# A change to a kernel

A Trainium2 kernel in raw Bass. Each change is traced through the code before it is run; then its result is given, and at the end why.

## The inputs

From the reference program:

~~~python
kernel_name = 'mk_adj_resnorm_d4_adj_r2_64a9f6'
~~~

The reference program's inputs, by name, type and shape:

~~~text
x: float32 [64, 128, 128]
adj: int32 [64, 128, 128]
nodemask: float32 [64, 128]
L0_gnn_W_fwd: float32 [128, 128]
L0_gnn_W_bwd: float32 [128, 128]
L0_gnn_W_loop: float32 [128, 128]
L0_gnn_Wg_fwd: float32 [128, 128]
L0_gnn_Wg_bwd: float32 [128, 128]
L0_gnn_Wg_loop: float32 [128, 128]
L0_gnn_b_fwd: float32 [39, 128]
L0_gnn_b_bwd: float32 [39, 128]
L0_gnn_b_loop: float32 [1, 128]
L0_gnn_bg_fwd: float32 [39, 128]
L0_gnn_bg_bwd: float32 [39, 128]
L0_gnn_bg_loop: float32 [1, 128]
L1_gnn_W: float32 [128, 128]
L1_gnn_a_1: float32 [128, 1]
L1_gnn_a_2: float32 [128, 1]
L1_gnn_a_12: float32 [128, 128]
L1_gnn_W_1: float32 [128, 128]
L1_gnn_W_2: float32 [128, 128]
L2_gnn_Wq: float32 [128, 128]
L2_gnn_bq: float32 [128]
L2_gnn_Wk: float32 [128, 128]
L2_gnn_bk: float32 [128]
L2_gnn_Wv: float32 [128, 128]
L2_gnn_bv: float32 [128]
L2_gnn_Wo: float32 [128, 128]
L2_gnn_bo: float32 [128]
L3_gnn_W: float32 [128, 128]
L3_gnn_a: float32 [32]
~~~

## The kernel

This version passes the check below. Parts that the changes do not touch are left out, as marked.

~~~python
from contextlib import ExitStack
import concourse.bass as bass
from concourse import mybir
F32 = mybir.dt.float32
BF16 = mybir.dt.bfloat16
I32 = mybir.dt.int32
ALU = mybir.AluOpType
ACT = mybir.ActivationFunctionType
AX = mybir.AxisListType
GRAPHS, N, D = 64, 128, 128
LAYERS = 4
G = 4
BATCHES = GRAPHS // G
W = G * D
HEADS = 8
HD = D // HEADS
HP = 32
HQ = 4
ALPHA = 0.2
EPS = 1e-5
MASKED = -1e30
LOWEST = -3e38
REL_LAST = 40
RELS = REL_LAST - 1
def need(eng, sem, value):
    if not isinstance(value, int) or value > 0:
        eng.wait_ge(sem, value)
def need_or(eng, sem, value, before, count):
    if isinstance(value, int) and value <= 0:
        eng.wait_ge(before, count)
    else:
        eng.wait_ge(sem, value)
SELECTOR_STEPS = (5, 7, 8, 9, 11, 12, 13, 17)
POOL_SET = 17
LEFT, ENTERED = (2, 4), 5
AHEAD, BEHIND = 4, 14
LAP, EARLY = 6, 2
def graph(t):
    return 0 <= t < GRAPHS
def real(b):
    return not isinstance(b, int) or 0 <= b < BATCHES
def every_batch(eng, body, before=False, after=0):
    for b in range(-1 if before else 0, BATCHES + after):
        body(b, b % 2, b // 2)
def later_layers(layer1, enter, layer2, layer3):
    for t in range(BATCHES + 1):
        layer1(t)
    enter()
    for t in range(1, ENTERED):
        layer2(t)
        if t in LEFT:
            layer1(BATCHES + 2 + LEFT.index(t))
    two_layers(layer2, layer3)
def two_layers(layer2, layer3):
    for t in range(ENTERED, GRAPHS):
        layer2(t)
    for t in range(GRAPHS + BEHIND):
        layer2(GRAPHS + t)
        layer3(t)
def build(nc, t, out):
    ctx = ExitStack()
    with ctx:
        def sb(name, shape, dt=F32):
            return ctx.enter_context(nc.sbuf_tensor(name, shape, dt))
        sems = {}
        def sem(name):
            if name not in sems:
                sems[name] = ctx.enter_context(nc.semaphore(name))
            return sems[name]
        def loaded(what, b):
            return (sem(f"{what}_loaded{b}"), 16) if b < BATCHES // 2 else (sem(f"loaded{b}"), 32)
        quad = ctx.enter_context(nc.psum_tensor("quad", [128, 2048], F32))
        pair = [quad[:, i * 1024:i * 1024 + 1024] for i in range(2)]
        pair += [ctx.enter_context(nc.psum_tensor(f"pair{i}", [128, 1024], F32))[:] for i in range(2, 4)]
        bank = [pair[i // 2][:, i % 2 * 512:i % 2 * 512 + 512] for i in range(8)]
        def cols(i, n=D):
            return slice(i * n, i * n + n)
        identf = sb("identf", [128, 128])
        identb = sb("identb", [128, 128], BF16)
# ... lines 80 to 84 left out
        NAT = ["L0_gnn_W_loop", "L0_gnn_Wg_loop", "L1_gnn_W", "L1_gnn_a_12", "L2_gnn_Wq", "L2_gnn_Wk",
# ... lines 86 to 120 left out
        X = sb("X", [128, GRAPHS * D])
# ... lines 122 to 154 left out
        P2 = [arena[:, cols(i, 2 * W)] for i in range(3)]
        pT2 = [arena[:, cols(3 + i, 2 * W)] for i in range(2)]
        kk = [arena[:, cols(5 + i, 2 * W)] for i in range(2)]
        on = [arena[:, cols(14 + i, W)] for i in range(2)]
# ... lines 159 to 163 left out
        rd3 = [sb(f"rd3{i}", [128, HEADS]) for i in range(2)]
        oT = [sb(f"oT{i}", [128, 2 * N]) for i in range(2)]
        eT = [sb(f"eT{s}", [128, W], BF16) for s in range(2)]
        ep = sb("ep", [128, G * 128], BF16)
        block = ctx.enter_context(nc.Block())
        def v3(ap, a):
            return ap.rearrange("p (a c) -> p a c", a=a)
        def x_of(b):
            return X[:, bass.ts(b, W)]
        def adj_of(b):
            return adj[:, bass.ts(b, W)]
        def heads_of(mask, b, g):
            return mask[:, bass.ts(G * b + g, N)].unsqueeze(1).broadcast_to([128, HQ, N])
        def terms_of(b):
            return mask1[:, bass.ts(b % 2, (G - 1) * HEADS * N)]
        def graphs_of(b):
            return terms_of(b).rearrange("p (h g c) -> p g h c", h=HEADS, g=G - 1)
        def y_of(L, b):
            return yb[(b + 2) % 4 if L == 3 else b % 2]
        def z_of(g, n):
            return bank[6 + g // 2][:, g % 2 * (D + 1):g % 2 * (D + 1) + n]
        def first_k(b):
            return bank[1] if b < 0 else bank[7]
        def first_q(b):
            return bank[2] if b < 0 else bank[7]
        def rows_of(t):
            return RING3[t % 5]
        def pv_bank(g):
            return bank[6] if g < GRAPHS - 1 else bank[4]
        def proj(t):
            return bank[0] if t < 0 else bank[5] if t == 0 else bank[6]
        def out_bank(b):
            return bank[5] if b == BATCHES - 2 else bank[6]
        prep = []
        def add(dst, lhsT, rhs=None, after=-1):
            prep.append((dst, lhsT, rhs, after))
            return len(prep) - 1
        add(hg_w["loop"][:, 0:D], nat["L0_gnn_W_loop"])
        p = add(gT["loop"][:], nat["L0_gnn_Wg_loop"])
        add(hg_w["loop"][:, D:2 * D], nat["L0_gnn_W_loop"], gT["loop"][:], p)
        first = len(prep)
        w1_at = add(w1T[:], nat["L1_gnn_W"], center[:])
        a12_at = add(a12T[:], nat["L1_gnn_a_12"])
        for half in range(2):
            add(w12c[:, cols(half)], center[:], w12[:, cols(half)])
        a12w_at = add(a12w[:], a12T[:], w1T[:], a12_at)
        oT_at = add(oT_w[:], nat["L2_gnn_Wo"])
        add(qT_w[:], nat["L2_gnn_Wq"])
        add(kT_w[:], nat["L2_gnn_Wk"])
        add(bil[:, 0:D - 1], w1T[:], a12w[:, 0:D - 1], a12w_at)
        add(bil[:, D - 1:D], w1T[:], a_cols[:, 1:2], w1_at)
        add(vT_w[:], nat["L2_gnn_Wv"])
# ... lines 216 to 223 left out
        def prep_bank(i):
            return bank[(1, 2, 6, 7)[i % 4]]
        def prep_copies(eng, copy, steps):
            for i in steps:
                dst = prep[i][0]
                eng.wait_ge(sem("prep_mm"), i + 1)
                copy(dst, prep_bank(i)[:, 0:dst.shape[-1]]).then_inc(sem("prep"), 1)
        def prep_pe(pe, steps):
            for i in steps:
                dst, lhsT, rhs, after = prep[i]
                need(pe, sem("prep"), max(after + 1, i - 3))
                o = prep_bank(i)[:, 0:dst.shape[-1]]
                if rhs is None:
                    last = nc.tensor.transpose(o, lhsT, identf[:])
                else:
                    last = nc.tensor.matmul(o, lhsT, rhs, start=True, stop=True)
                last.then_inc(sem("prep_mm"), 1)
            pe.wait_ge(sem("prep"), steps[-1] + 1)
# ... lines 242 to 249 left out
        STEPS = GRAPHS * (RELS + 1)
        def read_flag(eng):
            eng.wait_ge(sem("flag_set"), 1)
            return eng.value_load(flag[0:1, 0:1], min_val=0, max_val=1)
        def if_general(eng, value, body):
            with eng.If(value > 0):
                eng.wait_ge(sem("L0_norm_done"), BATCHES)
                body(eng)
                eng.wait_ge(sem("G_again"), 16 * BATCHES)
        def general_steps(eng, step, bias=None):
            step(0, 0, True, 0)
            with eng.Fori(1, GRAPHS) as g:
                step(g, g, True, 0)
            with eng.Fori(0, RELS) as r:
                if bias:
                    bias(r)
                with eng.Fori(0, GRAPHS) as g:
                    step(GRAPHS * (r + 1) + g, g, False, r)
        def general_sync(sp, value):
            def body(sp):
                def bias(r):
                    sp.wait_ge(sem("G_hg"), GRAPHS * (r + 1))
                    for i, n in enumerate(("b_fwd", "bg_fwd", "b_bwd", "bg_bwd")):
                        src = t[f"L0_gnn_{n}"][bass.ds(r, 1), :].rearrange("a d -> (a d)").partition_broadcast(128)
                        sp.dma_start(gbias[:, cols(i)], src).then_inc(sem("G_bias"), 16)
                def load(i, g, loop, r):
                    need(sp, sem("G_sum"), i)
                    sp.dma_start(gx, t["x"][bass.ds(g, 1)].rearrange("g n d -> (g n) d")).then_inc(sem("G_x"), 16)
                    sp.dma_start(ga, t["adj"][bass.ds(g, 1)].rearrange("g n d -> (g n) d")).then_inc(sem("G_adj"), 16)
                general_steps(sp, load, bias)
                def again(g):
                    sp.wait_ge(sem("G_sum"), STEPS)
                    need(sp, sem("G_y"), g)
                    sp.dma_start(gx, t["x"][bass.ds(g, 1)].rearrange("g n d -> (g n) d")).then_inc(sem("G_x"), 16)
                    sp.wait_ge(sem("G_norm"), g + 1)
                    sp.dma_start(X[:, bass.ts(g, D)], xg[:]).then_inc(sem("G_kept"), 16)
# ... lines 286 to 292 left out
        def find_flag(dve):
            dve.wait_ge(sem("top_mm"), 1)
            nc.vector.tensor_reduce(toprow[:], bank[0][0:1, 0:128], AX.X, ALU.max).then_inc(sem("top_set"), 1)
            dve.wait_ge(sem("top_set"), 2)
            nc.vector.tensor_scalar(flag[:], toprow[:], 1.0, None, ALU.is_ge).then_inc(sem("flag_set"), 1)
# ... lines 298 to 302 left out
                def bias(r):
                    dve.wait_ge(sem("G_onehot"), GRAPHS * (r + 1))
                    dve.wait_ge(sem("G_bias"), 64 * (r + 1))
                    nc.vector.tensor_scalar(rel[:], rel[:], 1.0, None, ALU.add).then_inc(sem("G_rel"), 1)
# ... lines 307 to 349 left out
        def masks_of_heads(dve):
            dve.wait_ge(sem("params"), sems["n_params"])
            dve.wait_ge(sem("pool_ready"), 1)
            nc.vector.tensor_reduce(evenodd[:], headmask[:].rearrange("p (a b) -> p b a", b=2), AX.X, ALU.add)\
              .then_inc(sem("kmask_set"), 1)
            dve.wait_ge(sem("kmask_set"), 1)
            nc.vector.tensor_scalar(bk2[:], evenodd[:], qk_bias[:, 1:2], None, ALU.mult).then_inc(sem("kmask_set"), 1)
# ... lines 357 to 369 left out
        def general_act(act, value):
            def body(act):
                prep_copies(act, nc.scalar.copy, range(usual, len(prep)))
                def step(i, g, loop, r):
                    act.wait_ge(sem("G_hg"), i + 1)
                    gate = v3(ghg, 4)[:, 1:(2 if loop else 4):2, :]
                    nc.scalar.activation(gate, gate, ACT.Sigmoid).then_inc(sem("G_gate"), 1)
                general_steps(act, step)
            if_general(act, value, body)
# ... lines 379 to 402 left out
            def body(pool):
                def norm(g):
                    need(pool, sem("G_kept"), 16 * g)
                    pool.wait_ge(sem("G_stats"), g + 1)
                    nc.gpsimd.tensor_tensor(gln[:, 2:3], gln[:, 1:2], neghalf[:, 0:1], ALU.pow)
                    pool.drain()
                    nc.gpsimd.tensor_scalar(xg[:], yb[0][:, 0:D], gln[:, 0:1], gln[:, 2:3], ALU.add, ALU.mult)\
                      .then_inc(sem("G_norm"), 1)
                norm(0)
                with pool.Fori(1, GRAPHS) as g:
                    norm(g)
            if_general(pool, value, body)
        @block.sync
        def _(sp):
# ... lines 417 to 427 left out
            def terms(b):
                sp.wait_ge(sem("L3_eT"), b + 1)
                need(sp, sem("L3_s_mm"), G * (b - 1))
                for part in range(3):
                    row = 32 * part + 2 * HEADS
                    sp.dma_start(terms_of(b)[row:row + 1, :].rearrange("p (h c) -> p h c", h=HEADS),
                                 eT[b % 2][32 * part:32 * part + HEADS, D:]).then_inc(sem("L3_terms"), 16)
# ... lines 435 to 446 left out
            sp.wait_ge(sem("stored"), 16 * (BATCHES + 1))
        def norm_pow(pool, L, b, s, turn):
            pool.wait_ge(sem(f"L{L}_stats_done"), b + 1)
            nc.gpsimd.tensor_tensor(ln[s][:, G:2 * G], ln[s][:, G:2 * G], neghalf[:], ALU.pow)\
              .then_inc(sem("rstd"), 1)
            pool.wait_ge(sem("rstd"), BATCHES * L + b + 1)
        def norm_scale(L, b, s, graphs):
            for g in graphs:
                last = nc.gpsimd.tensor_scalar(x_of(b)[:, cols(g)], y_of(L, b)[:, cols(g)], ln[s][:, g:g + 1],
                                               ln[s][:, G + g:G + g + 1], ALU.add, ALU.mult)
            if g == G - 1:
                last.then_inc(sem(f"L{L}_norm_done"), 1)
        def norm_pool(pool, L, b, s, turn):
            norm_pow(pool, L, b, s, turn)
            norm_scale(L, b, s, range(G))
        def y_slot_free(dve, L, b):
            if L == 3:
                if b in (2, 3):
                    dve.wait_ge(sem("L2_norm_done"), BATCHES - 3 + b)
                need(dve, sem("L3_norm_done"), b - 3)
            elif b < 2:
                if L > 0:
                    dve.wait_ge(sem(f"L{L - 1}_norm_done"), BATCHES - 1 + b)
            else:
                dve.wait_ge(sem(f"L{L}_norm_done"), b - 1)
        def stats_nodes(dve, L, b, s, graphs):
            dve.wait_ge(sem(f"L{L}_y_done"), b + 1)
            for g in graphs:
                nc.vector.bn_stats(bn[s][:, cols(g, 6)], y_of(L, b)[:, cols(g)])
        def stats_done(dve, L, s):
            dve.drain()
            for g in range(G):
                nc.vector.bn_aggr(mv[s][:, 3 * g:3 * g + 2], bn[s][:, cols(g, 6)])
            dve.drain()
            m = v3(mv[s][:], G)
            nc.vector.tensor_reduce(ln[s][:, 0:G], m[:, :, 0:1], AX.X, ALU.add, negate=True)
            nc.vector.tensor_reduce(ln[s][:, G:2 * G], m[:, :, 1:3], AX.X, ALU.add).then_inc(sem(f"L{L}_stats_done"), 1)
        def stats_dve(dve, L, b, s):
            stats_nodes(dve, L, b, s, range(G))
            stats_done(dve, L, s)
        @block.gpsimd
        def _(pool):
# ... lines 489 to 493 left out
            def select(out_, pattern, base, op=ALU.not_equal, fill=1.0, step=1):
                nonlocal steps
                nc.gpsimd.affine_select(out=out_, in_=out_, compare_op=op, fill=fill, base=base,
                                        pattern=pattern, channel_multiplier=step).then_inc(sem("pool_set"), 1)
                steps += 1
                pool.wait_ge(sem("pool_set"), steps)
# ... lines 500 to 517 left out
            nc.gpsimd.memset(ep[:].rearrange("p (g q c) -> p g q c", g=G, q=4)[:, :, 0:3, 2 * HEADS:3 * HEADS], 1.0)\
              .then_inc(sem("pool_ready"), 1)
            def layer0(b, s, turn):
                if b == BATCHES - 1:
                    value.append(read_flag(pool))
                norm_pool(pool, 0, b, s, turn)
            value = []
            every_batch(pool, layer0)
            general_pool(pool, value[0])
            def layer1(t):
# ... lines 528 to 540 left out
                if real(b):
                    norm_scale(1, b, b % 2, range(G))
            def residual(b):
                pool.wait_ge(sem("L1_elu"), b + 1)
                nc.gpsimd.tensor_tensor(yb[b % 2][:], elu[b % 2][:], x_of(b), ALU.add)\
                  .then_inc(sem("L1_y_done"), 1)
            def enter():
                norm_pool(pool, 1, BATCHES - 3, (BATCHES - 3) % 2, 0)
                layer2(0)
                residual(BATCHES - 2)
            def selectors(k):
# ... lines 552 to 559 left out
                elif k % 2:
                    select(v3(sel2[:], HEADS), [[-1, HEADS], [0, 128]], -32 * (k // 2 - 1))
                else:
                    select(v3(sel1[:], HEADS), [[-1, HEADS], [0, 128]], -32 * (k // 2 - 1) - HEADS)
            def layer2(t):
                if t in SELECTOR_STEPS:
                    selectors(SELECTOR_STEPS.index(t))
                if graph(t):
                    pool.wait_ge(sem("L2_max"), t + 1)
                    nc.gpsimd.tensor_tensor(v3(P2[t % 3], HEADS), v3(P2[t % 3], HEADS),
# ... lines 570 to 580 left out
                if j == 3 and real(b):
                    norm_pow(pool, 2, b, b % 2, b // 2)
                    norm_scale(2, b, b % 2, (0, 1))
                if j == 0 and real(b - 1):
                    norm_scale(2, b - 1, (b - 1) % 2, (2, 3))
            def last_graphs(k, end):
                b, s = BATCHES - 1, (BATCHES - 1) % 2
                rstd = ln[s][:, G:2 * G]
                pool.wait_ge(sem("last_stats"), end)
                nc.gpsimd.tensor_tensor(rstd[:, k:end], rstd[:, k:end], neghalf[:, k:end], ALU.pow).then_inc(sem("rstd"), 1)
                pool.wait_ge(sem("rstd"), LAYERS * BATCHES - 1 + (2 if k else 1))
                for i in range(k, end):
                    last = nc.gpsimd.tensor_scalar(x_of(b)[:, cols(i)], y_of(3, b)[:, cols(i)], ln[s][:, i:i + 1],
                                                   rstd[:, i:i + 1], ALU.add, ALU.mult)
                last.then_inc(sem("last_norm"), 1)
            def layer3(t):
                if graph(t - 1):
                    pool.wait_ge(sem("L3_max"), t)
                    p = rows_of(t - 1)
                    nc.gpsimd.tensor_tensor(v3(p, HEADS), v3(p, HEADS),
                                            nmx2[(t - 1) % 2][:].unsqueeze(2).broadcast_to([128, HEADS, N]), ALU.subtract)\
                      .then_inc(sem("L3_less_max"), 1)
                b, j = t // G, t % G
                if j == 0 and real(b - 2) and b - 2 < BATCHES - 1:
                    pool.wait_ge(sem("L3_on"), G * (b - 1))
                    y = y_of(3, b - 2)
                    nc.gpsimd.tensor_tensor(y[:], y[:], x_of(b - 2), ALU.add).then_inc(sem("L3_y_done"), 1)
                if j == 3 and real(b - 2) and b - 2 < BATCHES - 1:
                    norm_pow(pool, 3, b - 2, b % 2, b // 2)
                    norm_scale(3, b - 2, b % 2, (0, 1))
                if j == 0 and real(b - 3) and b - 3 < BATCHES - 1:
                    norm_scale(3, b - 3, (b - 3) % 2, (2, 3))
                if t == GRAPHS + 5:
                    last_graphs(0, G - 1)
                if t == GRAPHS + 6:
                    last_graphs(G - 1, G)
            later_layers(layer1, enter, layer2, layer3)
        @block.scalar
        def _(act):
            def row(ap, n):
                return ap.rearrange("a n -> (a n)").partition_broadcast(128) if len(ap.shape) == 2 else ap.partition_broadcast(128)
            def col(ap):
                return ap.rearrange("n a -> n a") if len(ap.shape) == 2 else ap.unsqueeze(1)
            act.dma_start(nat["L0_gnn_W_loop"], t["L0_gnn_W_loop"][:, :]).then_inc(sem("L0_params"), 16)
            act.dma_start(nat["L0_gnn_Wg_loop"], t["L0_gnn_Wg_loop"][:, :]).then_inc(sem("L0_params"), 16)
            act.wait_ge(sem("pool_set"), 1)
            for part in range(3):
                at = slice(32 * part, 32 * part + 1)
                for half, n in enumerate(("b_loop", "bg_loop")):
                    act.dma_start(bias_rest[at, cols(half)], t[f"L0_gnn_{n}"][:, :]).then_inc(sem("bias_loaded"), 16)
            nc.scalar.activation(act_warm[:], minus_one[:], ACT.Sigmoid)
            loads = [(nat[n], t[n][:, :]) for n in NAT[2:]]
            loads += [(a_cols[:, 0:1], col(t["L1_gnn_a_1"])), (a_cols[:, 1:2], col(t["L1_gnn_a_2"])),
                      (w12[:, 0:D], t["L1_gnn_W_1"][:, :]), (w12[:, D:2 * D], t["L1_gnn_W_2"][:, :]),
                      (qk_bias[:, 0:1], col(t["L2_gnn_bq"])), (qk_bias[:, 1:2], col(t["L2_gnn_bk"])),
                      (qk_bias[:, 3:4], col(t["L2_gnn_bv"])), (bo_row[:], row(t["L2_gnn_bo"], D)),
                      (a3_row[:], row(t["L3_gnn_a"], 2 * HD)),
                      (hg_bias[:, 0:D], row(t["L0_gnn_b_loop"], D)), (hg_bias[:, D:2 * D], row(t["L0_gnn_bg_loop"], D))]
            sems["n_params"] = 16 * len(loads)
            prep_copies(act, nc.scalar.copy, range(first))
            def layer0(b, s, turn):
                if real(b):
                    act.wait_ge(*loaded("adj", b))
# ... lines 644 to 646 left out
                if real(b + 1):
                    act.wait_ge(sem("L0_xT_mm"), b + 2)
                    need(act, sem("L0_hg_mm"), b)
                    nc.scalar.copy(xT[1 - s][:], bank[0]).then_inc(sem("L0_xT"), 1)
                if real(b):
                    act.wait_ge(sem("L0_hg_mm"), b + 1)
# ... lines 653 to 663 left out
            nc.scalar.mul(qk_bias[:, 2:3], qk_bias[:, 0:1], HD ** -0.5).then_inc(sem("bq_scaled"), 1)
            prep_copies(act, nc.scalar.copy, range(first, usual))
            general_act(act, read_flag(act))
            def exponential(b):
                act.wait_ge(sem("L1_less_max"), b + 1)
                need(act, sem("L1_pT_mm"), b - 1)
                nc.scalar.activation(e1[b % 2][:], lk[b % 2], ACT.Exp).then_inc(sem("L1_exp"), 1)
            def negative(b):
                act.wait_ge(sem("L1_z"), b + 1)
                need(act, sem("L1_y_done"), b - 1)
                nc.scalar.activation(elu[b % 2][:], z1[b % 2][:], ACT.Relu, bias=minus_one[:], scale=-1.0).then_inc(sem("L1_neg"), 1)
            def negative_exp(b):
                act.wait_ge(sem("L1_neg"), b + 1)
                nc.scalar.activation(elu[b % 2][:], elu[b % 2][:], ACT.Exp, scale=-1.0).then_inc(sem("L1_elu_exp"), 1)
            def transposed_out(b):
                act.wait_ge(sem("L1_pT_mm"), b + 1)
                need(act, sem("L1_z_mm"), b - 1)
                nc.scalar.copy(pT1[b % 2], bank[4]).then_inc(sem("L1_pT"), 1)
            def queries_in(b):
                act.wait_ge(sem("L2_xT_mm"), b + 1)
                if b == 0:
                    act.wait_ge(sem("L1_xw_mm"), BATCHES - 1)
                elif b == 1:
                    act.wait_ge(sem("L1_xw_mm"), BATCHES)
                else:
                    act.wait_ge(sem("L2_v_mm"), b - 1)
                nc.scalar.copy(xT[b % 2][:], proj(G * (b - 1))).then_inc(sem("L2_xT"), 1)
            def keys_out(b):
                act.wait_ge(sem("L2_k_mm"), b + 1)
                need(act, sem("L2_s_mm"), G * (b - 1))
                if b == 0:
                    act.wait_ge(sem("kmask_set"), 2)
                    act.wait_ge(sem("mask2_made"), BATCHES)
                k = kk[b % 2].rearrange("p (g e n) -> p e g n", g=G, e=2)
                for e in range(2):
                    last = nc.scalar.activation(k[:, e], v3(first_k(b - 1), G), ACT.Identity, bias=bk2[:, e:e + 1],
                                                scale=evenodd[:, e:e + 1])
                last.then_inc(sem("L2_k"), 1)
            def queries_out(b):
                act.wait_ge(sem("L2_q_mm"), b + 1)
                need(act, sem("L2_s_mm"), G * (b - 1))
                nc.scalar.activation(qT[b % 2], first_q(b - 1), ACT.Identity, bias=qk_bias[:, 2:3],
                                     scale=HD ** -0.5).then_inc(sem("L2_q"), 1)
            def enter():
                exponential(BATCHES - 1)
                keys_out(0)
                queries_out(0)
                transposed_out(BATCHES - 1)
                negative(BATCHES - 2)
                negative_exp(BATCHES - 2)
                layer2(0)
            def layer1(t):
# ... lines 716 to 721 left out
                if real(b):
                    exponential(b)
                b = t - 3
                if real(b):
# ... lines 726 to 731 left out
                if real(t):
                    act.wait_ge(sem("L1_xT_mm"), t + 1)
                    need(act, sem("L1_xw_mm"), t - 1)
                    if t == 0:
                        act.wait_ge(sem("ones_row"), 2)
                    nc.scalar.copy(xT[t % 2][0:D - 1, :], bank[0][0:D - 1, :]).then_inc(sem("L1_xT"), 1)
                if t == BATCHES:
                    queries_in(0)
# ... lines 740 to 746 left out
                if real(b):
# ... lines 748 to 751 left out
                    for i in range(2):
                        nc.scalar.copy(v3(y2x[s][:], G)[:, 2 * i:2 * i + 2, 0:D], v3(bank[3 + 2 * i], 2)[:, :, cols(1)])
                    for i in range(2):
                        last = nc.scalar.activation(v3(xw1[s][:, cols(i, 2 * D)], 2), v3(bank[3 + 2 * i], 2)[:, :, cols(0)],
                                                    ACT.Identity, bias=minus_one[:])
                    last.then_inc(sem("L1_xw"), 1)
            def slope(t):
                if graph(t):
                    act.wait_ge(sem("L3_s_mm"), t + 1)
                    need(act, sem("L3_max"), t - 1)
                    nc.scalar.activation(t3[t % 2], pair[t % 2], ACT.Relu, scale=ALPHA - 1.0).then_inc(sem("L3_scaled"), 1)
            def layer2(t):
                b, j = t // G, t % G
# ... lines 765 to 768 left out
                if t in (GRAPHS - 3, GRAPHS + 1):
                    first = t - GRAPHS + 3 >> 2
                    act.wait_ge(sem("L3_xT_mm"), first + 1)
                    nc.scalar.copy(xT[first][:], bank[6]).then_inc(sem("L3_xT"), 1)
                if t == GRAPHS - 1:
                    act.wait_ge(sem("L3_eT_mm"), 1)
                    nc.scalar.copy(eT[0][:], bank[7].bitcast(BF16)[:, 0:W]).then_inc(sem("L3_eT"), 1)
                if t == GRAPHS:
                    act.wait_ge(sem("L3_v_mm"), 1)
                    act.wait_ge(sem("L2_pv_mm"), GRAPHS - G)
                    nc.scalar.copy(vx[0][:].rearrange("p (a c) -> p a c", c=HP)[:, :, 0:HD],
                                   v3(bank[7], G * HEADS)).then_inc(sem("L3_v"), 1)
                if j == 1 and real(b):
                    act.wait_ge(sem("L2_v_mm"), b + 1)
                    need(act, sem("L2_pv_mm"), G * (b - 1))
                    nc.scalar.copy(vx[b % 2][:].rearrange("p (a c) -> p a c", c=HP)[:, :, 0:HD],
                                   v3(bank[7], G * HEADS)).then_inc(sem("L2_v"), 1)
                if j == 2 and real(b + 1):
                    keys_out(b + 1)
                if j == 3 and real(b + 1):
                    queries_out(b + 1)
                if graph(t - 3):
                    act.wait_ge(sem("L2_pv_mm"), t - 2)
                    need(act, sem("L2_out_mm"), t - 4)
                    nc.scalar.copy(oT[(t - 3) % 2][:], pv_bank(t - 3)[:, 0:2 * N]).then_inc(sem("L2_oT"), 1)
                if graph(t - 1):
                    act.wait_ge(sem("L2_less_max"), t)
                    p = P2[(t - 1) % 3]
                    nc.scalar.activation(p, p, ACT.Exp).then_inc(sem("L2_exp"), 1)
                if graph(t - 2):
                    act.wait_ge(sem("L2_pT_mm"), t - 1)
                    need(act, sem("L2_pv_mm"), t - 3)
                    nc.scalar.copy(pT2[t % 2], pair[2]).then_inc(sem("L2_pT"), 1)
            def values_out(b):
                act.wait_ge(sem("L3_v_mm"), b + 1)
                need(act, sem("L3_pv_mm"), G * (b - 1))
                nc.scalar.copy(vx[b % 2][:].rearrange("p (a c) -> p a c", c=HP)[:, :, 0:HD],
                               v3(bank[6], G * HEADS)).then_inc(sem("L3_v"), 1)
            def layer3(t):
                g = t - 5
                if graph(g):
                    act.wait_ge(sem("L3_pT_mm"), g + 1)
                    need(act, sem("L3_pv_mm"), g - 1)
                    nc.scalar.copy(pT2[g % 2], pair[2]).then_inc(sem("L3_pT"), 1)
                b, k = (t + AHEAD - 1) // G, (t + AHEAD - 1) % G
                if real(b) and b > 0:
                    if k == 0 and b > 1:
                        act.wait_ge(sem("L3_xT_mm"), b + 1)
                        need(act, sem("L3_v_mm"), b - 1)
                        nc.scalar.copy(xT[b % 2][:], bank[6]).then_inc(sem("L3_xT"), 1)
                if t == 4:
                    values_out(1)
                if t >= EARLY:
                    slope(t)
                if graph(g):
                    act.wait_ge(sem("L3_pv_mm"), g + 1)
                    need(act, sem("L3_out_mm"), g - 1)
                    nc.scalar.copy(oT[g % 2][:], bank[7][:, 0:2 * N]).then_inc(sem("L3_oT"), 1)
                if graph(t - 3):
                    act.wait_ge(sem("L3_less_max"), t - 2)
                    p = rows_of(t - 3)
                    nc.scalar.activation(p, p, ACT.Exp).then_inc(sem("L3_exp"), 1)
            later_layers(layer1, enter, layer2, layer3)
        def split_e(dve, b, o):
            e = v3(o[:, 0:G * 2 * HEADS], G)
            dve.wait_ge(sem("L3_e_mm"), b + 1)
            need(dve, sem("L3_eT_mm"), b)
            for part in range(3):
                at = v3(ep[:], G)[:, :, 32 * part:32 * part + 2 * HEADS]
                need(dve, sem("L3_split"), 5 * b + 2 * part)
                nc.vector.tensor_copy(at, e).then_inc(sem("L3_split"), 1)
                if part < 2:
                    dve.wait_ge(sem("L3_split"), 5 * b + 2 * part + 1)
                    nc.vector.tensor_tensor(e, e, at, ALU.subtract).then_inc(sem("L3_split"), 1)
        @block.vector
        def _(dve):
            for s in range(2):
                nc.vector.memset(v3(mv[s][:], G)[:, :, 2:3], EPS)
            nc.vector.memset(bias3[:], 0.0).then_inc(sem("dve_set"), 1)
            for s in range(2):
                nc.vector.memset(vx[s][:], 0.0).then_inc(sem("dve_set"), 1)
            dve.wait_ge(sem("dve_set"), 3)
            for s in range(2):
                nc.vector.memset(vx[s][:].rearrange("p (a c) -> p a c", c=HP)[:, :, HD:HD + 1], 1.0)
            dve.wait_ge(sem("dve_set"), 1)
            dve.wait_ge(sem("bias_loaded"), 96)
            for part in range(3):
# ... lines 856 to 862 left out
                if part < 2:
                    dve.wait_ge(sem("bias_split"), 2 * part + 2)
            def layer0(b, s, turn):
                if real(b):
                    dve.wait_ge(*loaded("adj", b))
# ... lines 868 to 916 left out
            def elu_sum(b):
                s = b % 2
                dve.wait_ge(sem("L1_elu_exp"), b + 1)
                nc.vector.scalar_tensor_tensor(elu[s][:], z1[s][:], -1.0, elu[s][:], ALU.max, ALU.add)\
                  .then_inc(sem("L1_elu"), 1)
            def normalised(b):
                s = b % 2
                dve.wait_ge(sem("L1_z_mm"), b + 1)
                nc.vector.reciprocal(rd1[s][:].rearrange("p (i g) -> p i g", i=2), v3(pair[3], 2)[:, :, D:2 * D + 2:D + 1])\
                  .then_inc(sem("L1_rden"), 1)
                dve.wait_ge(sem("L1_rden"), b + 1)
                for g in range(G):
                    last = nc.vector.scalar_tensor_tensor(z1[s][:, cols(g)], z_of(g, D), rd1[s][:, g:g + 1],
                                                          xw1[s][:, cols(g)], ALU.mult, ALU.add)
                last.then_inc(sem("L1_z"), 1)
            def enter():
                stats_dve(dve, 1, BATCHES - 3, (BATCHES - 3) % 2)
                layer2(0)
                elu_sum(BATCHES - 2)
                normalised(BATCHES - 1)
            def terms_out(b):
                dve.wait_ge(sem("L3_eT_mm"), b + 1)
                need(dve, sem("L3_s_mm"), G * (b - 1))
                nc.vector.tensor_copy(eT[b % 2][:], bank[6].bitcast(BF16)[:, 0:W]).then_inc(sem("L3_eT"), 1)
            def leaky_max(t):
                if graph(t):
                    p = rows_of(t)
                    if 2 <= t <= 4:
                        dve.wait_ge(sem("L2_pT_mm"), GRAPHS - 4 + t)
# ... lines 946 to 948 left out
                    need(dve, sem("L3_pT_mm"), t - 4)
                    need(dve, sem("L3_less_max"), t - 1)
                    for h in range(HEADS):
                        last = nc.vector.tensor_tensor_reduce(p[:, cols(h)], pair[t % 2][:, cols(h)], t3[t % 2][:, cols(h)],
                                                              1.0, LOWEST, ALU.add, ALU.max, nmx2[t % 2][:, h:h + 1])
                    last.then_inc(sem("L3_max"), 1)
            def layer2(t):
                b, j = t // G, t % G
# ... lines 957 to 996 left out
                if j == (1 if last else 3) and real(b - 2):
                    dve.wait_ge(sem("L2_o_mm"), b - 1)
                    dve.wait_ge(sem("L2_x_bo"), b - 1)
                    y_slot_free(dve, 2, b - 2)
                    nc.vector.tensor_tensor(yb[b % 2][:], out_bank(b - 2), x_of(b - 2), ALU.add).then_inc(sem("L2_y_done"), 1)
            def last_graphs(k):
                b, s = BATCHES - 1, (BATCHES - 1) % 2
                y, m = y_of(3, b)[:, cols(k)], mv[s][:, 3 * k:3 * k + 3]
                if k == 0:
                    dve.wait_ge(sem("L3_norm_done"), BATCHES - 2)
                dve.wait_ge(sem("L3_on"), GRAPHS - G + k + 1)
                nc.vector.tensor_tensor(y, y, x_of(b)[:, cols(k)], ALU.add).then_inc(sem("last_y"), 1)
                dve.wait_ge(sem("last_y"), k + 1)
                nc.vector.bn_stats(bn[s][:, cols(k, 6)], y)
                dve.drain()
                nc.vector.bn_aggr(m[:, 0:2], bn[s][:, cols(k, 6)])
                dve.drain()
                nc.vector.tensor_reduce(ln[s][:, k:k + 1], m[:, 0:1], AX.X, ALU.add, negate=True)
                nc.vector.tensor_reduce(ln[s][:, G + k:G + k + 1], m[:, 1:3], AX.X, ALU.add).then_inc(sem("last_stats"), 1)
            def layer3(t):
                g = t - 6
                o = bank[7][:, 2 * N:4 * N].rearrange("p (h c) -> p h c", h=HEADS)
                if graph(g):
                    if g % G == 0:
                        y_slot_free(dve, 3, g // G)
                    dve.wait_ge(sem("L3_out_mm"), g + 1)
                    nc.vector.reciprocal(rd3[g % 2][:], o[:, :, HD]).then_inc(sem("L3_rden"), 1)
                    dve.wait_ge(sem("L3_rden"), g + 1)
                    nc.vector.tensor_tensor(v3(y_of(3, g // G)[:, cols(g % G)], HEADS), o[:, :, 0:HD],
                                            rd3[g % 2][:].unsqueeze(2).broadcast_to([128, HEADS, HD]), ALU.mult)\
                      .then_inc(sem("L3_on"), 1)
                b, k = (t + AHEAD - 1) // G, (t + AHEAD - 1) % G
                if k == 2 and real(b) and b > 1:
                    terms_out(b)
                b, j = t // G, t % G
                if t > EARLY:
                    leaky_max(t - 1)
                b, k = (t + AHEAD - 1) // G, (t + AHEAD - 1) % G
                if k == 3 and real(b) and b > 1:
                    dve.wait_ge(sem("L3_v_mm"), b + 1)
                    need(dve, sem("L3_pv_mm"), G * (b - 1))
                    nc.vector.tensor_copy(vx[b % 2][:].rearrange("p (a c) -> p a c", c=HP)[:, :, 0:HD],
                                          v3(bank[6], G * HEADS)).then_inc(sem("L3_v"), 1)
                if k == 1 and real(b) and b > 1:
                    split_e(dve, b, bank[6])
                b = t // G
                if j == 3 and real(b - 2) and b - 2 < BATCHES - 1:
                    stats_done(dve, 3, b % 2)
                if graph(g) and g >= GRAPHS - G:
                    last_graphs(g - GRAPHS + G)
                if j in (1, 2) and real(b - 2) and b - 2 < BATCHES - 1:
                    stats_nodes(dve, 3, b - 2, b % 2, (2 * j - 2, 2 * j - 1))
            later_layers(layer1, enter, layer2, layer3)
        @block.tensor
        def _(pe):
# ... lines 1052 to 1055 left out
            def transposes(dst, src, n):
                for i in range(n):
                    last = nc.tensor.transpose(dst[:, cols(i)], src[:, cols(i)], identf[:])
                return last
            def layer0(b, s, turn):
                if real(b + 1):
                    pe.wait_ge(*loaded("x", b + 1))
# ... lines 1063 to 1130 left out
            def turn_p(b):
                pe.wait_ge(sem("L1_exp"), b + 1)
                need(pe, sem("L1_pT"), b)
                transposes(bank[4], e1[b % 2], G).then_inc(sem("L1_pT_mm"), 1)
            def aggregate(b):
                pe.wait_ge(sem("L1_pT"), b + 1)
                pe.wait_ge(sem("L1_xw"), b + 1)
                need(pe, sem("L1_z"), b)
                for g in range(G):
                    last = mm(z_of(g, D + 1), pT1[b % 2][:, cols(g)], y2x[b % 2][:, cols(g, D + 1)], start=True, stop=True)
                last.then_inc(sem("L1_z_mm"), 1)
            def enter():
                turn_p(BATCHES - 1)
                pe.wait_ge(sem("L1_xw"), BATCHES)
                layer2(0)
                aggregate(BATCHES - 1)
            def scores(t):
                b, j = t // G, t % G
                if not graph(t):
                    return
                if j == 0:
                    pe.wait_ge(sem("L3_eT"), b + 1)
                if t == 0:
                    pe.wait_ge(sem("pool_set"), POOL_SET)
                if t < 2:
                    pe.wait_ge(sem("L2_masked"), GRAPHS)
                need(pe, sem("L3_max"), t - 1)
                for i in range(2):
                    o = bank[2 * (t % 2) + i]
                    mm(o, identb[:], heads_of(mask2, b, j), start=True, stop=False)
                    if j == 1 and i == 0:
                        pe.wait_ge(sem("L3_terms"), 32 * (G - 1) + 16 * 3 * (b + 1))
                    if j:
                        last = mm(o, eT[b % 2][:, cols(j)], graphs_of(b)[:, j - 1, HQ * i:HQ * i + HQ], start=False, stop=True)
                        continue
                    mm(o, eT[b % 2][:, cols(j)], sel1[:, cols(i, HQ * 128)], start=False, stop=False)
                    for h in range(HQ):
                        last = mm(o[:, cols(h)], sel2[:, cols(HQ * i + h)], eT[b % 2][:, cols(j)],
                                  start=False, stop=h == HQ - 1)
                last.then_inc(sem("L3_s_mm"), 1)
            def logit_terms(b, o):
                for i in range(G):
                    last = mm(o[:, cols(i, 2 * HEADS)], xT[b % 2][:, cols(i)], wh_w[:, D:], start=True, stop=True)
                last.then_inc(sem("L3_e_mm"), 1)
            def terms_back(b, o):
                pe.wait_ge(sem("L3_split"), 5 * (b + 1))
                for i in range(G):
                    last = nc.tensor.transpose(o.bitcast(BF16)[:, cols(i)], ep[:, cols(i)], identb[:])
                last.then_inc(sem("L3_eT_mm"), 1)
            def values(b, o):
                for i in range(G):
                    last = mm(o[:, cols(i)], xT[b % 2][:, cols(i)], wh_w[:, 0:D], start=True, stop=True)
                last.then_inc(sem("L3_v_mm"), 1)
            def back(b):
                if b < BATCHES - 2:
                    need(pe, sem("L2_oT"), G * (b + 2))
                elif b == BATCHES - 2:
                    pe.wait_ge(sem("L2_pT"), GRAPHS)
                else:
                    pe.wait_ge(sem("L3_v"), 2)
                pe.wait_ge(sem("L2_on"), G * (b + 1))
                transposes(out_bank(b), on[b % 2], G).then_inc(sem("L2_onT_mm"), 1)
            def project_out(b):
                pe.wait_ge(sem("L2_onT"), b + 1)
                for g in range(G):
                    last = mm(out_bank(b)[:, cols(g)], onT[:, cols(g)], oT_w[:], start=True, stop=True)
                last.then_inc(sem("L2_o_mm"), 1)
            def layer2(t):
                b, j = t // G, t % G
                s = b % 2
                if graph(t):
                    if j == 0:
                        pe.wait_ge(sem("L2_k"), b + 1)
# ... lines 1204 to 1241 left out
                g = t - 3
                if graph(g):
                    pe.wait_ge(sem("L2_pT"), g + 1)
                    need(pe, sem("L2_oT"), g)
                    if j == 0:
                        need(pe, sem("L2_y_done"), b - 2)
                    if j == 1 and real(b + 1):
                        pe.wait_ge(sem("L2_xT"), b + 2)
# ... lines 1250 to 1257 left out
                    for h in range(HEADS):
                        last = mm(pv_bank(g)[HP * (h % 4):HP * (h % 4) + HP, cols(h // 4)],
                                  vx[g // G % 2][:, cols(HEADS * (g % G) + h, HP)], pT2[g % 2][:, cols(h)],
                                  start=True, stop=True)
                    last.then_inc(sem("L2_pv_mm"), 1)
                if graph(t - 2):
                    pe.wait_ge(sem("L2_exp"), t - 1)
                    need(pe, sem("L2_pT"), t - 2)
                    if t == 2:
                        pe.wait_ge(sem("L2_xT"), 2)
                    for i in range(2):
                        last = transposes(bank[4 + i], P2[(t - 2) % 3][:, cols(i, W)], HQ)
                    last.then_inc(sem("L2_pT_mm"), 1)
                g = t - 4
                if graph(g):
                    pe.wait_ge(sem("L2_oT"), g + 1)
                    need(pe, sem("L2_on"), g)
# ... lines 1275 to 1283 left out
                        pe.wait_ge(sem("L3_eT"), 1)
                    if t == GRAPHS:
                        pe.wait_ge(sem("L3_v"), 1)
                    transposes(bank[7], oT[g % 2], 2).then_inc(sem("L2_out_mm"), 1)
                if j == 0 and real(b + 1):
                    pe.wait_ge(sem("L1_norm_done"), b + 2)
                    need(pe, sem("L2_oT"), t - 2)
                    need(pe, sem("L2_y_done"), b - 2)
                    transposes(proj(t), x_of(b + 1), G).then_inc(sem("L2_xT_mm"), 1)
                if t == GRAPHS - 4:
                    pe.wait_ge(sem("L2_norm_done"), 1)
                    pe.wait_ge(sem("L2_oT"), t - 2)
                    pe.wait_ge(sem("L2_y_done"), b - 2)
                    transposes(proj(t), x_of(0), G).then_inc(sem("L3_xT_mm"), 1)
                if t == GRAPHS + 2:
                    back(BATCHES - 2)
                if j == 3 and real(b - 2) and b - 2 < BATCHES - 1:
                    need(pe, sem("L2_oT"), min(t - 2, GRAPHS))
                    project_out(b - 2)
                if t == GRAPHS + 4:
                    back(BATCHES - 1)
                if t == GRAPHS + 5:
                    pe.wait_ge(sem("L3_xT"), 3)
                    project_out(BATCHES - 1)
            def layer3(t):
                if t >= LAP:
                    scores(t)
                g = t - 5
                if graph(g):
                    pe.wait_ge(sem("L3_pT"), g + 1)
                    need(pe, sem("L3_on"), g)
                    if g % G == 0:
                        pe.wait_ge(sem("L3_v"), g // G + 1)
                    for h in range(HEADS):
                        last = mm(bank[7][HP * (h % 4):HP * (h % 4) + HP, cols(h // 4)],
                                  vx[g // G % 2][:, cols(HEADS * (g % G) + h, HP)], pT2[g % 2][:, cols(h)],
                                  start=True, stop=True)
                    last.then_inc(sem("L3_pv_mm"), 1)
                if graph(t - 4):
                    pe.wait_ge(sem("L3_exp"), t - 3)
                    need_or(pe, sem("L3_pT"), t - 4, sem("L2_y_done"), BATCHES - 1)
                    for i in range(2):
                        last = transposes(bank[4 + i], rows_of(t - 4)[:, cols(i, W)], HQ)
                    last.then_inc(sem("L3_pT_mm"), 1)
                if graph(g):
                    pe.wait_ge(sem("L3_oT"), g + 1)
                    transposes(bank[7][:, 2 * N:4 * N], oT[g % 2], 2).then_inc(sem("L3_out_mm"), 1)
                b, k = (t + AHEAD) // G, (t + AHEAD) % G
                if real(b) and b > 0:
                    o = bank[6]
                    if k == 0:
                        pe.wait_ge(sem("L2_norm_done"), b + 1)
                        pe.wait_ge(sem("L3_v"), b)
                        if b == 1:
                            pe.wait_ge(sem("L2_oT"), GRAPHS - 2)
                        if b == 2:
                            pe.wait_ge(sem("L2_onT"), BATCHES)
                        transposes(o, x_of(b), G).then_inc(sem("L3_xT_mm"), 1)
                    if k == 1:
                        pe.wait_ge(sem("L3_xT"), b + 1)
                        if b == 1:
                            pe.wait_ge(sem("L2_oT"), GRAPHS - 1)
                        if b == 2:
                            pe.wait_ge(sem("L2_y_done"), BATCHES)
                        logit_terms(b, o)
                    if k == 2:
                        terms_back(b, o)
                    if k == 3:
                        pe.wait_ge(sem("L3_eT"), b + 1)
                        values(b, o)
            later_layers(layer1, enter, layer2, layer3)
def kernel(**inputs):
# ... lines 1356 to 1360 left out
    for name, value in inputs.items():
        a = np.ascontiguousarray(value)
        arrays[f"in_{name}"] = a
        handles[name] = nc.dram_tensor(f"in_{name}", a.shape, mybir.dt.from_np(a.dtype), kind="ExternalInput").ap()
    out = nc.dram_tensor("out", (GRAPHS, N, D), F32, kind="ExternalOutput").ap()
    build(nc, handles, out)
    result = run_bass_kernel_spmd(nc, [arrays], core_ids=[0])
    return result.results[0]["out"]
~~~

## The check

Each version is built for the chip and then run in the instruction-level simulator with its race detector on. The run must end, and the outputs must be finite and agree with the reference within bounds. A version can fail by a data race, a semaphore race, a deadlock, NaN or inf, wrong values, a read of memory that it has not written, or a refusal by the build. The simulator fills memory that was never written with NaN and refuses most reads of bytes that still belong to an earlier tile. The race detector takes semaphore waits and drains, with what follows from them, as order. Queue order serves between TensorE's matmuls and transposes, except in the row-tile case below; on another engine it does not order a compute instruction's write after an earlier compute instruction's read, whatever the distance. It also counts as data races, when nothing orders them, two engines on one PSUM bank and 32-partition quadrant, reads included; two matmuls from different row tiles of one tiling mode into one bank and quadrant; and two Pool instructions in which different Q7 cores both read or both write the same 16 partitions, the cores being counted from each operand's start partition. A wait on an engine's compute instruction covers its earlier compute instructions. Most reads of SBUF or PSUM bytes last written under another tensor's name are refused, padding included.

## Change 1, to the kernel above

~~~diff
--- before.py
+++ after.py
@@ -188,6 +188,8 @@
             return bank[2] if b < 0 else bank[7]
         def rows_of(t):
             return RING3[t % 5]
+        def turned(g):
+            return pair[0] if g in (GRAPHS - 4, GRAPHS - 2) else pair[2]
         def pv_bank(g):
             return bank[6] if g < GRAPHS - 1 else bank[4]
         def proj(t):
@@ -607,9 +609,10 @@
                     nc.gpsimd.tensor_tensor(y[:], y[:], x_of(b - 2), ALU.add).then_inc(sem("L3_y_done"), 1)
                 if j == 3 and real(b - 2) and b - 2 < BATCHES - 1:
                     norm_pow(pool, 3, b - 2, b % 2, b // 2)
-                    norm_scale(3, b - 2, b % 2, (0, 1))
+                    if t != GRAPHS - 1:
+                        norm_scale(3, b - 2, b % 2, (0, 1))
                 if j == 0 and real(b - 3) and b - 3 < BATCHES - 1:
-                    norm_scale(3, b - 3, (b - 3) % 2, (2, 3))
+                    norm_scale(3, b - 3, (b - 3) % 2, range(G) if t == GRAPHS else (2, 3))
                 if t == GRAPHS + 5:
                     last_graphs(0, G - 1)
                 if t == GRAPHS + 6:
@@ -804,12 +807,23 @@
                 need(act, sem("L3_pv_mm"), G * (b - 1))
                 nc.scalar.copy(vx[b % 2][:].rearrange("p (a c) -> p a c", c=HP)[:, :, 0:HD],
                                v3(bank[6], G * HEADS)).then_inc(sem("L3_v"), 1)
+            def attended(g):
+                act.wait_ge(sem("L3_pv_mm"), g + 1)
+                need(act, sem("L3_out_mm"), g - 1)
+                nc.scalar.copy(oT[g % 2][:], bank[7][:, 0:2 * N]).then_inc(sem("L3_oT"), 1)
+            def exponential(t):
+                if graph(t):
+                    act.wait_ge(sem("L3_less_max"), t + 1)
+                    p = rows_of(t)
+                    nc.scalar.activation(p, p, ACT.Exp).then_inc(sem("L3_exp"), 1)
             def layer3(t):
                 g = t - 5
                 if graph(g):
                     act.wait_ge(sem("L3_pT_mm"), g + 1)
                     need(act, sem("L3_pv_mm"), g - 1)
-                    nc.scalar.copy(pT2[g % 2], pair[2]).then_inc(sem("L3_pT"), 1)
+                    nc.scalar.copy(pT2[g % 2], turned(g)).then_inc(sem("L3_pT"), 1)
+                if t >= GRAPHS:
+                    exponential(t - 3)
                 b, k = (t + AHEAD - 1) // G, (t + AHEAD - 1) % G
                 if real(b) and b > 0:
                     if k == 0 and b > 1:
@@ -821,13 +835,9 @@
                 if t >= EARLY:
                     slope(t)
                 if graph(g):
-                    act.wait_ge(sem("L3_pv_mm"), g + 1)
-                    need(act, sem("L3_out_mm"), g - 1)
-                    nc.scalar.copy(oT[g % 2][:], bank[7][:, 0:2 * N]).then_inc(sem("L3_oT"), 1)
-                if graph(t - 3):
-                    act.wait_ge(sem("L3_less_max"), t - 2)
-                    p = rows_of(t - 3)
-                    nc.scalar.activation(p, p, ACT.Exp).then_inc(sem("L3_exp"), 1)
+                    attended(g)
+                if t < GRAPHS:
+                    exponential(t - 3)
             later_layers(layer1, enter, layer2, layer3)
         def split_e(dve, b, o):
             e = v3(o[:, 0:G * 2 * HEADS], G)
@@ -1305,9 +1315,22 @@
                 if t == GRAPHS + 5:
                     pe.wait_ge(sem("L3_xT"), 3)
                     project_out(BATCHES - 1)
+            def turn(g):
+                if not graph(g):
+                    return
+                pe.wait_ge(sem("L3_exp"), g + 1)
+                if g == GRAPHS - 4:
+                    pe.wait_ge(sem("L3_max"), GRAPHS - 1)
+                else:
+                    need_or(pe, sem("L3_pT"), g - 1 if g > GRAPHS - 4 else g, sem("L2_y_done"), BATCHES - 1)
+                for i in range(2):
+                    last = transposes(turned(g)[:, cols(i, W)], rows_of(g)[:, cols(i, W)], HQ)
+                last.then_inc(sem("L3_pT_mm"), 1)
             def layer3(t):
                 if t >= LAP:
                     scores(t)
+                if t >= GRAPHS:
+                    turn(t - 4)
                 g = t - 5
                 if graph(g):
                     pe.wait_ge(sem("L3_pT"), g + 1)
@@ -1319,12 +1342,8 @@
                                   vx[g // G % 2][:, cols(HEADS * (g % G) + h, HP)], pT2[g % 2][:, cols(h)],
                                   start=True, stop=True)
                     last.then_inc(sem("L3_pv_mm"), 1)
-                if graph(t - 4):
-                    pe.wait_ge(sem("L3_exp"), t - 3)
-                    need_or(pe, sem("L3_pT"), t - 4, sem("L2_y_done"), BATCHES - 1)
-                    for i in range(2):
-                        last = transposes(bank[4 + i], rows_of(t - 4)[:, cols(i, W)], HQ)
-                    last.then_inc(sem("L3_pT_mm"), 1)
+                if t < GRAPHS:
+                    turn(t - 4)
                 if graph(g):
                     pe.wait_ge(sem("L3_oT"), g + 1)
                     transposes(bank[7][:, 2 * N:4 * N], oT[g % 2], 2).then_inc(sem("L3_out_mm"), 1)
~~~

### Trace

1. The hunks, in order.
- `turned(g)`: `pair[0]` (banks 0, 1) for g = 60, 62, else `pair[2]` (banks 4, 5).
- Pool `layer3`: at t = 63 the scaling of graphs (0, 1) is skipped; at t = 64 all four graphs are scaled. Touches `X`, `yb`, `ln`, `L3_norm_done`.
- ScalarE: new `attended`, a second `exponential`; the `pT2` copy reads `turned(g)`; for t ≥ 64 the Exp moves up behind that copy.
- ScalarE: the inline `oT` copy and Exp are replaced by calls.
- TensorE: new `turn(g)` with changed waits; for t ≥ 64 it runs before the PV matmuls.
- TensorE: the old transpose block becomes `turn(t - 4)` for t < 64.

2. The name `exponential`. The ScalarE block already has `def exponential(b)` for layer 1. The new `def exponential(t)` sits at the same indent, in the same function `_(act)`, so it rebinds the same local. `layer1` and `enter` look the name up when called, and the call is `later_layers(layer1, enter, layer2, layer3)`, after both definitions. So `exponential(b)` in `layer1` and `exponential(BATCHES - 1)` in `enter` now run the layer-3 body.

3. What layer 1 emits. For the first real batch, b = 0: `graph(0)` holds, so ScalarE gets `act.wait_ge(sem("L3_less_max"), 1)`, then an in-place Exp on `rows_of(0)` raising `L3_exp`. For b = 15 it waits for `L3_less_max` ≥ 16. The operands are the ones layer 3 already uses, so nothing printed makes the build refuse. The old body held the increment `.then_inc(sem("L1_exp"), 1)`; it is now dead code, and no other printed line raises `L1_exp`. Its wait on `L1_less_max` and the write of `e1` go with it.

4. Can `L3_less_max` reach 1 at that point? Following the producers back:
- Pool raises it in `layer3` after `pool.wait_ge(sem("L3_max"), t)`, first at t = 1.
- `L3_max` comes from `leaky_max` on VectorE, which reads `t3`, written by `slope` on ScalarE after `L3_s_mm`.
- `L3_s_mm` comes from `scores` on TensorE, which for t = 0 waits for `L3_eT` ≥ 1.
- The first `L3_eT` increment is ScalarE's copy in `layer2` at `t == GRAPHS - 1`; later ones come from `terms_out`, printed only for b > 1 in VectorE's `layer3`.
Pool's own `layer3` follows its layer-1 `residual`, which waits on `L1_elu`, raised by `elu_sum` after `L1_elu_exp`, raised by ScalarE's `negative_exp`. `enter` calls that for batch 14 after `exponential(15)`, and Pool's `enter` runs `residual(BATCHES - 2)`, waiting for `L1_elu` ≥ 15. ScalarE stops at its first layer-1 `exponential`, ahead of all this in its stream. The cycle is: ScalarE waits on Pool's `layer3`, Pool's `enter` waits on VectorE's `elu_sum(14)`, VectorE waits on ScalarE's `negative_exp(14)`, which is behind the blocked wait. Every link is in printed lines.

5. TensorE has a second dead end: `turn_p` opens with `pe.wait_ge(sem("L1_exp"), b + 1)`, and `enter` calls `turn_p(BATCHES - 1)`, needing 16 on a semaphore that stays 0. The Trainium skill, "Debugging Trainium Hangs", lists an unsatisfiable set of semaphore waits as the first usual cause of a hang; this is that case.

6. Could something else fail before the stall? Up to the first `exponential` call the emitted streams equal the passing version's. The misplaced Exp never starts, since its wait is never met, so `RING3` is neither read unwritten nor raced on. `e1` is not read, since `turn_p` blocks first. Other engines run unchanged instructions behind unchanged waits until each blocks. The changed layer-3 code on every engine lies behind layer-1 and layer-2 waits that depend on ScalarE. Parts of `layer1`, `layer2` and `leaky_max` are left out; the cycle does not rest on them.

7. The remaining places, unreachable but traced. `turn` by step:
- t = 63: `turn(59)` into `pair[2]`, after `L3_pT` ≥ 59 (copy of graph 58 done), as before.
- t = 64: `turn(60)` into `pair[0]`, after `L3_max` ≥ 63. The last scores in `pair[0]` are graph 62, read by `leaky_max(62)`, whose end is count 63. `slope(62)` also reads it; on ScalarE it comes at t = 62, before Exp of graph 60 at t = 63, so the `L3_exp` ≥ 61 wait covers it in the intended counting.
- t = 65: `turn(61)` into `pair[2]`, `L3_pT` ≥ 60, the copy of graph 59, its last reader.
- t = 66: `turn(62)` into `pair[0]`, `L3_pT` ≥ 61, the copy of graph 60.
- t = 67: `turn(63)` into `pair[2]`, `L3_pT` ≥ 62, the copy of graph 61.
Each overwrite follows the previous reader. `turned(g)[:, cols(i, W)]` is 512 fp32 columns, one bank, like `bank[4 + i]`.

8. Progress in the tail. `turn(60)` needs `L3_max` ≥ 63, from `leaky_max(62)` at VectorE t = 63, which needs `L3_pT_mm` ≥ 58 and `L3_less_max` ≥ 61, all from earlier steps. `turn(61)` at t = 65 needs Exp of graph 61, issued at ScalarE t = 64 after the copy of graph 59; that needs `L3_less_max` ≥ 62 from Pool t = 62. These resolve, so the reorder alone holds no cycle.

9. Pool. At t = 63, b = 15, j = 3: `norm_pow` for batch 13, slot 1. At t = 64, b = 16, j = 0: batch b − 3 = 13, slot 1, graphs 0 to 3, with one `L3_norm_done` increment at g = 3, the same count as before. The `rstd` wait in `norm_pow` still precedes the reads of `ln[1]`. The next writer of `ln[1]`, VectorE's `last_graphs(0)`, waits for `L3_norm_done` ≥ 14, which that increment supplies. The add for batch 14 at t = 64 touches `yb[0]`, while batch 13 uses `yb[3]`; they are disjoint.

10. `attended(g)` carries both waits of the removed block. The moved Exp works on `rows_of(t - 3)` and its neighbours touch `pT2` and `oT`, different buffers.

11. Weighing. The layer-3 reorder closes on its own waits. The rebinding of `exponential` is certain on every schedule: ScalarE blocks in layer 1 on `L3_less_max`, `L1_exp` is never raised, and no wrong access executes first. The doubled `L3_exp` increments never fire. The forecast is a deadlock early in layer 1.

Verdict before the run: it deadlocks (chance of passing: 2 in 100).

### Result

The version deadlocked.

~~~text
DeadlockException: Deadlock detected!
simulate(): machine quiescent with 43 timeline(s) still parked — deadlock:
  core 0 I-1555: parked on SemWait { wait: SyncWait { sync_type: semaphore, id: 162, ant_name: Some("L3_less_max"), wait_mode: sem_ge_imm, wait_value: Some(1), wait_reg: None }, receive_overhead_ns: 8 }
  core 0 I-198: parked on SemWait { wait: SyncWait { sync_type: semaphore, id: 135, ant_name: Some("pool_set"), wait_mode: sem_ge_imm, wait_value: Some(17), wait_reg: None }, receive_overhead_ns: 0 }
  core 0 I-3971: parked on SemWait { wait: SyncWait { sync_type: semaphore, id: 187, ant_name: Some("L1_scaled"), wait_mode: sem_ge_imm, wait_value: Some(2), wait_reg: None }, receive_overhead_ns: 7 }
[cut]
~~~

## Trying a fix

Steps 2 to 4 found this: I-1555, parked on `L3_less_max` for 1, is the layer-3 body entered from layer 1 through the rebound `exponential`. The list is cut after three waits. The new function needs its own name, at its definition and both calls.

~~~diff
--- before.py
+++ after.py
@@ -812,5 +812,5 @@
                 need(act, sem("L3_out_mm"), g - 1)
                 nc.scalar.copy(oT[g % 2][:], bank[7][:, 0:2 * N]).then_inc(sem("L3_oT"), 1)
-            def exponential(t):
+            def exponential3(t):
                 if graph(t):
                     act.wait_ge(sem("L3_less_max"), t + 1)
@@ -824,5 +824,5 @@
                     nc.scalar.copy(pT2[g % 2], turned(g)).then_inc(sem("L3_pT"), 1)
                 if t >= GRAPHS:
-                    exponential(t - 3)
+                    exponential3(t - 3)
                 b, k = (t + AHEAD - 1) // G, (t + AHEAD - 1) % G
                 if real(b) and b > 0:
@@ -838,5 +838,5 @@
                     attended(g)
                 if t < GRAPHS:
-                    exponential(t - 3)
+                    exponential3(t - 3)
             later_layers(layer1, enter, layer2, layer3)
         def split_e(dve, b, o):
~~~

Layer 1 gets back its wait on `L1_less_max` and the increment of `L1_exp`, so `turn_p` can proceed, and `L3_exp` is raised once per graph. No count or space changes. The risk is a second fault in the tail, which now runs for the first time; the waits of `turn` for graphs 60 to 63 and the Pool scaling of batch 13 close in steps 7 to 9. Left-out lines keep a small doubt. Chance of passing: 90 in 100.

The patched version passed the check.

The run confirms that the rename lets the program end, and that the layer-3 reorder agrees with the reference under the detector; it was not run on a chip. No hunk was tested alone, so each is accepted only together with the others. The patch cures the fault, adds no wait and gives up no part of the change. The message names no engine; that I-1555 comes from the layer-1 call follows from steps 2 to 4, and the run bears it out, since the patch changes only which body that call reaches.

## Why change 1 failed

The rule is Python's: a second `def` of a name in one Python function rebinds it, and closures look the name up when they are called. Before the change, the calls in `layer1` and `enter` were protected because layer 1's `def exponential(b)` was the only printed definition of that name in the ScalarE block.

A chip would hang too (not run): the cycle holds on every schedule, and the Trainium skill, "Debugging Trainium Hangs", names unsatisfiable semaphore waits as a cause of hangs.

The trace in hindsight. Step 2 decided it, and steps 3 and 4 derived the parked wait and the cycle. In step 4, the link from `slope` to `leaky_max` has no printed wait (part of `leaky_max` is left out), but the cycle through Pool's `residual` does not need it. Step 3 took b = 0 with its assignment left out; the wait value 1 agrees. On step 6's doubt, the message reports the deadlock and no earlier fault. The patched version keeps the layer-3 waits of steps 7 to 10, so the check accepts that reorder.

To carry over. When a change adds a helper `def` inside an engine's block, search that function for an earlier definition of the same name, since closures called after both definitions get the later body with its waits and increments.
